# A change to a kernel

A Trainium2 kernel in raw Bass. Each change is traced through the code before it is run; then its result is given, and at the end why.

## The inputs

From the reference program:

~~~python
kernel_name = 'mk_cond_resid_d2_seqx_r2_0c5fbf'
~~~

The reference program's inputs, by name, type and shape:

~~~text
x: float32 [32, 128, 2048]
itok_B_0_7: int32 [32]
itok_B_2182_4065: int32 [32]
itok_B_78_3631: int32 [32]
_lenS: int32 [32]
L0_cond_W_sess: float32 [8, 128, 256]
L0_cond_b_sess: float32 [8, 256]
L0_cond_W2: float32 [256, 128]
L0_cond_b2: float32 [128]
L1_cond_log_dt: float32 [128]
L1_cond_C: float32 [128, 64, 2]
L1_cond_log_A_real: float32 [128, 64]
L1_cond_A_imag: float32 [128, 64]
L1_cond_D: float32 [128]
~~~

## The kernel

This version passes the check below. Parts that the changes do not touch are left out, as marked.

~~~python
import math
from contextlib import ExitStack
import concourse.bass as bass
from concourse import mybir
F32 = mybir.dt.float32
BF16 = mybir.dt.bfloat16
I32 = mybir.dt.int32
ACT = mybir.ActivationFunctionType
ALU = mybir.AluOpType
P = 128
B, CH, L = 32, 128, 2048
HID, SESS, MODES = 256, 8, 64
T = 128
SUP = 2 * T
NSUP = L // SUP
BLK = 512
NBLK = L // BLK
NPAR = 6
F, RHO, ALPHA, BETA, GAIN_D, GAIN_O = range(NPAR)
KPAD = 3 * T
LOG2E = math.log2(math.e)
LN2_HI = 0.693359375
LN2_LO = math.log(2.0) - LN2_HI
POWERS = (1.0, 16.0, float(SUP), 2.0 * SUP)
NPOW = len(POWERS)
ROUND = 1.5 * 2.0 ** 23
TWO_PI = 6.283185
def session_and_state_space_layer(nc, x, sid, seq_len, out_len, chan_count, w_sess, b_sess, w2, b2,
                                  log_dt, c_in, log_a, a_imag, d_in, out):
    ctx = ExitStack()
    with ctx:
        def sb(name, shape, dt=F32):
            return ctx.enter_context(nc.sbuf_tensor(name, shape, dt))
        def sem(name):
            return ctx.enter_context(nc.semaphore(name))
        def pair(name, shape, dt=F32, n=2):
            return [sb(f"{name}{i}", shape, dt) for i in range(n)]
        mid_dram = nc.dram_tensor("mid_scratch", [NSUP // 2, B, CH, 2 * SUP], F32, kind="Internal").ap()
        kpad_dram = nc.dram_tensor("kernel_scratch", [CH, 2, KPAD], BF16, kind="Internal").ap()
# ... lines 40 to 42 left out
        d_rows = sb("d_rows", [P, CH // 4])
        w2_raw = sb("w2_raw", [P, 2, CH])
        b2_col = sb("b2_col", [P, 1])
# ... lines 46 to 48 left out
        len_i = sb("len_i", [P, B], I32)
# ... lines 50 to 53 left out
        part = sb("part", [P, 1])
        time_row = sb("time_row", [P, L])
        sgn = sb("sgn", [P, 1])
        zeros = sb("zeros", [P, 2, T], BF16)
        onehot = sb("onehot", [SESS, B])
        ccf = sb("ccf", [P, B])
        cmask = sb("cmask", [P, B])
        lenf = sb("lenf", [P, B])
        bias = sb("bias", [P, B, 2])
        w2hi = sb("w2hi", [P, 2, CH], BF16)
        w2lo = sb("w2lo", [P, 2, CH], BF16)
        ex = [sb(f"ex{i}", [P, MODES + 1]) for i in range(4)]
# ... lines 66 to 69 left out
        l_re = sb("l_re", [P, 16, CH])
        l_im = sb("l_im", [P, 16, CH])
        z1 = sb("z1", [P, 16, CH])
        z2 = sb("z2", [P, 16, CH])
        x1 = sb("x1", [P, 16, CH])
        seed = sb("seed", [P, NPOW, CH])
        seed_re = sb("seed_re", [P, NPOW, CH])
        seed_im = sb("seed_im", [P, NPOW, CH])
        seed_t = [sb(f"seed_t{i}", [P, NPOW, CH]) for i in range(2)]
        blend_t = sb("blend_t", [P, 6, CH])
        taps = sb("taps", [P, CH // 4, 16])
        taps_half = sb("taps_half", [P, 2, CH // 4, 16], BF16)
# ... lines 82 to 85 left out
        x_hi = sb("x_hi", [P, 4, BLK], BF16)
        x_lo = sb("x_lo", [P, 4, BLK], BF16)
        w_raw = pair("w_raw", [P, HID])
        w_m = sb("w_m", [P, HID])
        w_hi = pair("w_hi", [P, HID], BF16)
        w_lo = pair("w_lo", [P, HID], BF16)
        len_col = pair("len_col", [P, 1])
        bias_col = pair("bias_col", [P, 2])
        g32 = sb("g32", [P, 2, 2, BLK])
        g_hi = pair("g_hi", [P, 2, BLK], BF16)
        g_lo = pair("g_lo", [P, 2, BLK], BF16)
        tmask = pair("tmask", [P, BLK])
        mid_m = pair("mid_m", [P, BLK])
        SLOTS, GH = 4, 2
        xt = [x_in[s // 2][:, s % 2 * 1024:s % 2 * 1024 + 1024].rearrange(
# ... lines 101 to 116 left out
        cols = pair("cols", [P, 6, GH])
        gain = sb("gain", [P, 2, P])
        y_m = pair("y_m", [P, 2, SUP])
        o_sb = pair("o_sb", [P, GH, 2, SUP])
        bank = [ctx.enter_context(nc.psum_tensor(f"bank{i}", [P, 512], F32)) for i in range(8)]
        hid_ps = [[bank[2 * i + h] for h in range(2)] for i in range(2)]
        mid_ps = [bank[4], bank[5]]
# ... lines 124 to 133 left out
        waves = sem("waves")
        to_pe = sem("to_pe")
        pe_setup = sem("pe_setup")
        tables_ready = sem("tables_ready")
        kernel_ready = sem("kernel_ready")
        kpad_out = sem("kpad_out")
        x_loaded = [[sem(f"x_loaded{i}_{j}") for j in range(2)] for i in range(2)]
        w_loaded = [sem(f"w_loaded{i}") for i in range(2)]
        w_step = sem("w_step")
        w_ready = sem("w_ready")
        x_high = sem("x_high")
        x_low = sem("x_low")
        mask_ready = sem("mask_ready")
        hid_ready = sem("hid_ready")
        gelu_done = sem("gelu_done")
        g_high = sem("g_high")
        g_low = sem("g_low")
        mid_ready = sem("mid_ready")
        mid_masked = sem("mid_masked")
# ... lines 153 to 182 left out
        block = ctx.enter_context(nc.Block())
        def wait(eng, s, value):
            if not isinstance(value, int) or value > 0:
                eng.wait_ge(s, value)
        def peeled(eng, count, body):
            body(0, True, False)
            with eng.Fori(1, count - 1) as i:
                body(i, False, False)
            body(count - 1, False, True)
        def pair_row(table, j, n, outer):
            v = table[:, :, bass.ds(j * GH, GH)].rearrange("p r g -> p g r")
            return v.unsqueeze(3).to_broadcast([P, GH, 16, n]) if outer else v.unsqueeze(2).to_broadcast([P, GH, n, 16])
        BPI = 2
        NI1 = B // BPI
        HPI = SLOTS * GH
        NI2 = CH // HPI
        PPI = SLOTS
        KA = 1024 // SUP
        @block.sync
        def _(sp):
# ... lines 203 to 210 left out
            ):
                sp.dma_start(dst, src).then_inc(params_in, 16)
            for g in range(4):
                sp.dma_start(d_rows[32 * g:32 * g + 1, :],
# ... lines 215 to 219 left out
            HALF = L // 2
            def load_half(b, s, half):
                sp.dma_start(x_in[s][:, half * HALF:(half + 1) * HALF],
                             x[bass.ds(b, 1), :, half * HALF:(half + 1) * HALF].rearrange("a c t -> (a c) t")
                             ).then_inc(x_loaded[s][half], 16)
                if half == 0:
                    session = sp.value_load(sid_row[0:1, bass.ds(b, 1)], min_val=0, max_val=SESS - 1)
                    sp.dma_start(w_raw[s][:, :], w_sess[bass.ds(session, 1), :, :].rearrange("a c h -> (a c) h")
                                 ).then_inc(w_loaded[s], 16)
# ... lines 229 to 248 left out
            def load_group(g, s):
                src = bass.AP(tensor=mid_dram.tensor, offset=0,
                              ap=[[CH * 2 * SUP, P], [2 * SUP, CH], [1, 2 * SUP]])
                sp.dma_start(xt[s][:, :, :, :].rearrange("p g a t -> p g (a t)"),
                             src[:, bass.ds(g * GH, GH), :]).then_inc(xt_loaded[s], 16)
                src = bass.AP(tensor=kpad_dram.tensor, offset=0, ap=[[1, P], [KPAD, 2 * CH], [1, SUP]])
                sp.dma_start(toep[s][:, :, :, :].rearrange("p g c t -> p (g c) t"),
                             src[:, bass.ds(g * 2 * GH, 2 * GH), :]).then_inc(toep_loaded[s], 16)
            for s in range(SLOTS):
                load_group(s, s)
            def store_pairs(i, first, last):
                for q in range(PPI):
                    j = i * PPI + q
                    sp.wait_ge(o_ready, GH * j + GH)
                    for k in range(KA):
                        c0 = k * 2 * SUP
                        sp.dma_start(out[:, bass.ds(GH * j, GH), c0:c0 + 2 * SUP],
                                     o_sb[q % 2][k * B:(k + 1) * B, :, :, :].rearrange("b g a t -> b g (a t)")
                                     ).then_inc(o_stored[q % 2], 16)
                    if not last:
                        load_group((i + 1) * SLOTS + q, q)
# ... lines 270 to 273 left out
        def _(pool):
            steps = [0]
            def link(ins):
                steps[0] += 1
                ins.then_inc(pool_step, 1)
                pool.wait_ge(pool_step, steps[0])
            for m in (ident[:, :], swap[:, :], zeros[:, :, :], taps[:, :, :]):
# ... lines 281 to 293 left out
            for m in s32:
                link(pool.memset(m[:, :, 0:B], 0.0))
            pool.drain().then_inc(consts, 1)
            def low_half(i, u):
                n, s, q = i * BPI * NBLK + u, u // NBLK % BPI, u % NBLK
                pool.wait_ge(x_high, n + 1)
                pool.tensor_tensor(x_lo[:, q, :], x_in[s][:, q * BLK:(q + 1) * BLK], x_hi[:, q, :],
                                   ALU.subtract).then_inc(x_low, 1)
            def add_x(i, u):
                n, s, q = i * BPI * NBLK + u, u // NBLK % BPI, u % NBLK
                cols = slice(q * BLK, (q + 1) * BLK)
                pool.wait_ge(mid_masked, n + 1)
                if q % 2 == 0:
                    wait(pool, mid_stored[s][q // 2], 16 * i)
                pool.tensor_tensor(
                    mid_out[s][:, cols].rearrange("p (c t) -> p c t", t=T)[:, :, T - 1::-1],
                    mid_m[u % 2][:, :].rearrange("p (c t) -> p c t", t=T),
                    x_in[s][:, cols].rearrange("p (c t) -> p c t", t=T), ALU.add).then_inc(mid_added, 1)
            low_half(0, 0)
            low_half(0, 1)
            def blocks_pool(i, first, last):
                for u in range(BPI * NBLK):
                    if not (last and u >= BPI * NBLK - 2):
                        low_half(i, u + 2)
                    if u > 0:
                        add_x(i, u - 1)
                    elif not first:
                        add_x(i - 1, BPI * NBLK - 1)
            peeled(pool, NI1, blocks_pool)
            add_x(NI1 - 1, BPI * NBLK - 1)
            def powers(j, q):
                wait(pool, e_low, j - 3)
                wait(pool, e_ready, j)
                pool.tensor_tensor(etmp[0][:, :, :, :], pair_row(l_re, j, 16, True), pair_row(z1, j, 16, False),
                                   ALU.mult).then_inc(e_step, 1)
                pool.tensor_tensor(etmp[1][:, :, :, :], pair_row(l_im, j, 16, True), pair_row(z2, j, 16, False),
                                   ALU.mult).then_inc(e_step, 1)
                pool.wait_ge(e_step, 2 * j + 2)
                pool.tensor_tensor(e32[q][:, :, :, :], etmp[0][:, :, :, :], etmp[1][:, :, :, :],
                                   ALU.add).then_inc(e_ready, 1)
            def state_low(j, q):
                pool.wait_ge(s_high, j + 1)
                pool.tensor_tensor(s_lo[q % 2][:, :, :], s32[q % 2][:, :, :], s_hi[q % 2][:, :, :],
                                   ALU.subtract).then_inc(s_low, 1)
            def add_input(h, u):
                s, g = u // GH, u % GH
                pool.wait_ge(y_masked, h + 1)
                if g == 0:
                    wait(pool, o_stored[s % 2], (h - u % (2 * GH)) // (2 * GH) * (16 * KA) if isinstance(h, int)
                         else (h - u % (2 * GH)) * (16 * KA // (2 * GH)))
                pool.tensor_tensor(
                    o_sb[s % 2][:, g, :, :].rearrange("p a (c t) -> p a c t", t=T),
                    y_m[u % 2][:, :, :].rearrange("p a (c t) -> p a c t", t=T),
                    xt[s][:, g, :, :].rearrange("p a (c t) -> p a c t", t=T)[:, :, :, T - 1::-1],
                    ALU.add).then_inc(o_ready, 1)
# ... lines 349 to 351 left out
            def pairs_pool(i, first, last):
                for q in range(PPI):
                    j = i * PPI + q
                    start = first and q == 0
                    if not start:
                        state_low(j - 1, q + 1)
                    if not (last and q >= PPI - 2):
                        powers(j + 2, (q + 2) % PPI)
                    if not start:
                        for g in range(GH):
                            add_input(GH * (j - 1) + g, (GH * (q - 1) + g) % HPI)
# ... lines 363 to 367 left out
        def _(act):
            act.wait_ge(waves_in, 1)
            act.activation(hv[4][:, :], hv[2][:, :], ACT.Sin, scale=TWO_PI).then_inc(waves, 1)
            act.activation(hv[5][:, :], hv[2][:, :], ACT.Sin, scale=TWO_PI / 2).then_inc(waves, 1)
            act.activation(hv[6][:, :], par[:, RHO, 0, :], ACT.Tanh, scale=-0.5).then_inc(waves, 1)
            act.wait_ge(waves_in, 2)
            act.activation(seed[:, :, :], seed[:, :, :], ACT.Tanh, scale=-0.5).then_inc(waves, 1)
            act.wait_ge(waves_in, 4)
            act.activation(seed_im[:, :, :], seed_im[:, :, :], ACT.Sin, scale=TWO_PI).then_inc(waves, 1)
            act.activation(seed_re[:, :, :], seed_re[:, :, :], ACT.Sin, scale=TWO_PI).then_inc(waves, 1)
            def store_kernel():
                act.wait_ge(consts, 1)
                act.dma_start(kpad_dram[:, :, 0:T - 1], zeros[:, :, 0:T - 1]).then_inc(kpad_out, 16)
                act.wait_ge(kernel_ready, 1)
                for g in range(4):
                    for half in range(2):
                        act.dma_start(bass.AP(tensor=kpad_dram.tensor, offset=(g * 32 * 2 + half) * KPAD + T - 1,
                                              ap=[[16, 16], [2 * KPAD, 32], [1, 16]]),
                                      taps_half[32 * g:32 * g + 16, half, :, :]).then_inc(kpad_out, 16)
            def gelus(i, first, last):
                for u in range(BPI * NBLK):
                    n = i * BPI * NBLK + u
                    wait(act, g_low, n - 1)
                    for h in range(2):
                        act.wait_ge(hid_ready, 2 * n + h + 1)
                        act.activation(g32[:, u % 2, h, :], hid_ps[u % 2][h][:, :], ACT.Gelu,
                                       bias=bias_col[u // NBLK][:, h:h + 1]
                                       ).then_inc(gelu_done, 1)
                    act.wait_ge(gelu_done, 2 * n + 2)
                    wait(act, mid_ready, n - 1)
                    act.activation(g_hi[u % 2][:, :, :], g32[:, u % 2, :, :], ACT.Copy).then_inc(g_high, 1)
                if first:
                    store_kernel()
            peeled(act, NI1, gelus)
            def high(dst, src, s):
                act.activation(dst, src, ACT.Copy).then_inc(s, 1)
            def state_high(j, q):
                act.wait_ge(state_ready, 4 * j + 4)
                wait(act, y_done, GH * (j - 1))
                high(s_hi[q % 2][:, :, :], s32[q % 2][:, :, :], s_high)
            def input_high(h, u):
                act.wait_ge(u_turned, h + 1)
                wait(act, y_local, h - 3)
                high(u_hi[u % 4][:, :, :], up_ps[:, :].rearrange("p (c k) -> p c k", c=2), u_high)
            def matrix_high(j):
                act.wait_ge(b_made, j + 1)
                wait(act, v_done, j)
                high(b_hi[:, :, :], bt_ps[:, :].rearrange("p (g c) -> p g c", g=GH), b_high)
            def powers_high(j, q):
                act.wait_ge(e_ready, j + 1)
                wait(act, y_done, GH * (j - 1))
                high(e_hi[q % 2][:, :, :], e32[q % 4][:, :, :, :].rearrange("p g a b -> p g (a b)"), e_high)
            def diagonals(dst, k, q, s):
                for g in range(GH):
                    act.activation(dst[:, g, :], ident[:, :], ACT.Copy, scale=cols[q % 2][:, k, g:g + 1]).then_inc(s, 1)
            def gain_diagonals(j, q):
                act.wait_ge(cols_ready, j + 1)
                wait(act, b_made, j)
                diagonals(gain, 0, q, gain_diag)
            def step_diagonals(j, q, k):
                if k == 2:
                    wait(act, state_added, 4 * (j - 1))
                    act.wait_ge(cols_ready, j + 1)
                diagonals((r_sb if k == 2 else r2_sb)[q % 2], k, q, r_diag)
# ... lines 432 to 456 left out
        def _(dve):
            done = {}
            def link(ins, s=None):
                s = s or dve_step
                done[s.name] = done.get(s.name, 0) + 1
                ins.then_inc(s, 1)
                dve.wait_ge(s, done[s.name])
            def ts(o, i, a, op0, b=None, op1=ALU.bypass, s=None):
                if b is None:
                    link(dve.tensor_scalar(o, i, a, None, op0), s)
                else:
                    link(dve.tensor_scalar(o, i, a, b, op0, op1), s)
            def tt(o, a, b, op, s=None):
                link(dve.tensor_tensor(o, a, b, op), s)
            def stt(o, a, c, op0, b, op1, s=None):
                link(dve.scalar_tensor_tensor(o, a, c, b, op0, op1), s)
            dve.wait_ge(params_in, 16 * (10 + 4 + KA))
            dve.wait_ge(consts, 1)
            link(dve.tensor_copy(onehot[:, :], sid8[:, :]))
            ts(onehot[:, :], onehot[:, :], part[0:SESS, :], ALU.is_equal, s=to_pe)
            link(dve.tensor_copy(ccf[:, :], cc_i[:, :]))
            ts(cmask[:, :], ccf[:, :], part[:, :], ALU.is_gt)
            link(dve.tensor_copy(lenf[:, :], len_i[:, :]))
            link(dve.tensor_copy(w2hi[:, :, :], w2_raw[:, :, :]))
            tt(w2lo[:, :, :], w2_raw[:, :, :], w2hi[:, :, :], ALU.subtract)
            link(dve.tensor_copy(blend_t[:, 0, 0:1], olen_i[:, :]))
# ... lines 483 to 546 left out
            ts(par[:, GAIN_O, 0, :], h_[7], -2.0, ALU.mult)
            ts(par[:, GAIN_O, 1, :], h_[7], -2.0, ALU.mult, s=to_pe)
            dve.wait_ge(pe_setup, 1)
            link(dve.tensor_copy(bias[:, :, :], bank[7][:, 0:2 * B].rearrange("p (c b) -> p b c", c=2)))
            dve.wait_ge(pe_setup, 2)
            for k in range(2):
                link(dve.tensor_copy(par_t[:, 3 * k:3 * k + 3, :],
# ... lines 554 to 574 left out
            for k in (2, 3):
                link(dve.tensor_copy(blend_t[:, 2 * k - 2, :], seed_re[:, k, :]))
                ts(blend_t[:, 2 * k - 1, :], seed_im[:, k, :], sgn[:, :], ALU.mult)
            tmp = [m[:, :].rearrange("p (r h) -> p r h", h=CH) for m in mid_out]
            def powers_of(k, re, im):
                link(dve.memset(re[:, 0, :], 1.0))
                link(dve.memset(im[:, 0, :], 0.0))
                link(dve.tensor_copy(re[:, 1, :], seed_re[:, k, :]))
                link(dve.tensor_copy(im[:, 1, :], seed_im[:, k, :]))
                for n, m in ((1, 1), (2, 2), (4, 4), (8, 7)):
                    top_re = re[:, n, :].unsqueeze(1).to_broadcast([P, m, CH])
                    top_im = im[:, n, :].unsqueeze(1).to_broadcast([P, m, CH])
                    low, new, t = slice(1, m + 1), slice(n + 1, n + m + 1), slice(0, m)
                    dve.tensor_tensor(tmp[0][:, t, :], re[:, low, :], top_re, ALU.mult)
                    tt(tmp[1][:, t, :], im[:, low, :], top_im, ALU.mult)
                    tt(re[:, new, :], tmp[0][:, t, :], tmp[1][:, t, :], ALU.subtract)
                    dve.tensor_tensor(tmp[0][:, t, :], re[:, low, :], top_im, ALU.mult)
                    tt(tmp[1][:, t, :], im[:, low, :], top_re, ALU.mult)
                    tt(im[:, new, :], tmp[0][:, t, :], tmp[1][:, t, :], ALU.add)
            powers_of(1, l_re[:, :, :], l_im[:, :, :])
            row = lambda p: p.unsqueeze(1).to_broadcast([P, 16, CH])
            dve.tensor_tensor(tmp[0], l_re[:, :, :], row(alpha), ALU.mult)
            tt(tmp[1], l_im[:, :, :], row(beta), ALU.mult)
            tt(x1[:, :, :], tmp[0], tmp[1], ALU.add)
            powers_of(0, z1[:, :, :], z2[:, :, :])
            top, low = slice(0, MODES), slice(MODES, P)
            link(dve.tensor_copy(tmp[0][low], z1[low, :, :]))
            link(dve.tensor_copy(z1[low, :, :], z2[low, :, :]))
            link(dve.tensor_copy(z2[low, :, :], tmp[0][low]))
            ts(z2[top, :, :], z2[top, :, :], -1.0, ALU.mult, s=to_pe)
            def kernel_taps():
                dve.wait_ge(pe_setup, 3)
                for g in range(4):
                    rows = slice(32 * g, 32 * g + 16)
                    link(dve.tensor_copy(taps[rows, :, :], bank[7][rows, :].rearrange("p (h r) -> p h r", r=16)))
                    one = slice(32 * g, 32 * g + 1)
                    tt(taps[one, :, 0], taps[one, :, 0], d_rows[one, :], ALU.add)
                link(dve.tensor_copy(taps_half[:, 0, :, :], taps[:, :, :]))
                tt(taps_half[:, 1, :, :], taps[:, :, :], taps_half[:, 0, :, :], ALU.subtract, s=kernel_ready)
                dve.drain().then_inc(tables_ready, 1)
            def weights(b, s):
                dve.wait_ge(w_loaded[s], w_count(b, s))
                wait(dve, hid_ready, 2 * NBLK * (b - 1))
                wait(dve, w_ready, b)
                keep = cmask[:, bass.ds(b, 1)]
                dve.tensor_scalar(w_m[:, :], w_raw[s][:, :], keep, None, ALU.mult).then_inc(w_step, 1)
                dve.tensor_copy(len_col[s][:, :], lenf[:, bass.ds(b, 1)])
                dve.tensor_copy(bias_col[s][:, :], bias[:, bass.ds(b, 1), :].rearrange("p a h -> p (a h)"))
                dve.wait_ge(w_step, 2 * b + 1)
                dve.tensor_copy(w_hi[s][:, :], w_m[:, :]).then_inc(w_step, 1)
                dve.wait_ge(w_step, 2 * b + 2)
                dve.tensor_tensor(w_lo[s][:, :], w_m[:, :], w_hi[s][:, :], ALU.subtract).then_inc(w_ready, 1)
            def w_count(b, s):
                return (b - s) * (16 // BPI) + 16
            def high_half(i, u):
                n, s, q = i * BPI * NBLK + u, u // NBLK % BPI, u % NBLK
                if q % 2 == 0:
                    dve.wait_ge(x_loaded[s][q // 2], 16 * i + 16 + 16 * (u // (BPI * NBLK)))
                wait(dve, hid_ready, 2 * n - 6)
                dve.tensor_copy(x_hi[:, q, :], x_in[s][:, q * BLK:(q + 1) * BLK]).then_inc(x_high, 1)
            def time_mask(n, u):
                cols = slice(u % NBLK * BLK, (u % NBLK + 1) * BLK)
                wait(dve, mid_masked, n - 1)
                dve.tensor_scalar(tmask[u % 2][:, :], time_row[:, cols], len_col[u // NBLK][:, :], None,
                                  ALU.is_lt).then_inc(mask_ready, 1)
            def mask_block(n, u):
                dve.wait_ge(mid_ready, n + 1)
                dve.wait_ge(mask_ready, n + 1)
                wait(dve, mid_added, n - 1)
                dve.scalar_tensor_tensor(mid_m[u % 2][:, :], mid_ps[u % 2][:, :], b2_col[:, :], tmask[u % 2][:, :],
                                         ALU.add, ALU.mult).then_inc(mid_masked, 1)
            def blocks(i, first, last):
                for u in range(BPI * NBLK):
                    n, b = i * BPI * NBLK + u, i * BPI + u // NBLK
                    if u % NBLK == NBLK - 1 and not (last and u == BPI * NBLK - 1):
                        weights(b + 1, (u // NBLK + 1) % BPI)
                    if not (last and u >= BPI * NBLK - 2):
                        high_half(i, u + 2)
                    dve.wait_ge(g_high, n + 1)
                    wait(dve, mid_ready, n - 1)
                    dve.tensor_tensor(g_lo[u % 2][:, :, :], g32[:, u % 2, :, :], g_hi[u % 2][:, :, :],
                                      ALU.subtract).then_inc(g_low, 1)
                    if not (first and u == 0):
                        mask_block(n - 1, (u - 1) % (BPI * NBLK))
                    time_mask(n, u)
                    if first and u == NBLK - 1:
                        kernel_taps()
            weights(0, 0)
            high_half(0, 0)
            high_half(0, 1)
            peeled(dve, NI1, blocks)
            mask_block(B * NBLK - 1, BPI * NBLK - 1)
            def columns(j, q):
                wait(dve, r_ready, 2 * GH * (j - 1))
                dve.tensor_copy(cols[q % 2][:, :, :], blend_t[:, :, bass.ds(GH * j, GH)]).then_inc(cols_ready, 1)
            def off_diagonals(dst, k, q, s):
                for g in range(GH):
                    dve.scalar_tensor_tensor(dst[:, g, :], swap[:, :], cols[q % 2][:, k + 1, g:g + 1], dst[:, g, :],
                                             ALU.mult, ALU.add).then_inc(s, 1)
            def gains(j, q):
                dve.wait_ge(gain_diag, GH * j + GH)
                off_diagonals(gain, 0, q, gain_ready)
            def transition(j, q, k):
                dve.wait_ge(r_diag, 2 * GH * j + k // 2 * GH)
                off_diagonals((r_sb if k == 2 else r2_sb)[q % 2], k, q, r_ready)
            def keep_states(k, j, q):
                if k == 0:
                    dve.wait_ge(v_done, j + 1)
                    wait(dve, s_low, j - 1)
                    dst, src, n = 4, 0, 3
                else:
                    dve.wait_ge(state_added, 4 * j + k)
                    dst, src, n = (k, 3 + k, 1) if k < 4 else (5, 1, 3)
                dve.tensor_copy(s32[q % 2][:, :, dst * B:(dst + n) * B],
                                v_ps[q % 2][:, :, src * B:(src + n) * B]
                                ).then_inc(state_first if k == 0 else state_ready, 1)
            def input_low(h, u):
                dve.wait_ge(u_high, h + 1)
                dve.tensor_tensor(u_lo[u % 4][:, :, :], up_ps[:, :].rearrange("p (c k) -> p c k", c=2),
                                  u_hi[u % 4][:, :, :], ALU.subtract).then_inc(u_low, 1)
            def matrix_low(j):
                dve.wait_ge(b_high, j + 1)
                dve.tensor_tensor(b_lo[:, :, :], bt_ps[:, :].rearrange("p (g c) -> p g c", g=GH), b_hi[:, :, :],
                                  ALU.subtract).then_inc(b_low, 1)
            def powers_low(j, q):
                dve.wait_ge(e_high, j + 1)
                dve.tensor_tensor(e_lo[q % 2][:, :, :], e32[q][:, :, :, :].rearrange("p g a b -> p g (a b)"),
                                  e_hi[q % 2][:, :, :], ALU.subtract).then_inc(e_low, 1)
            def mask_output(h, u):
                dve.wait_ge(y_done, h + 1)
                wait(dve, o_ready, h - 1)
                dve.tensor_tensor(y_m[u % 2][:, :, :], y_ps[u % 4][:, :].rearrange("p (a t) -> p a t", a=2),
                                  omask[:, :, :], ALU.mult).then_inc(y_masked, 1)
# ... lines 708 to 748 left out
        def _(pe):
            pe.wait_ge(to_pe, 1)
            for h in range(2):
                ins = pe.matmul(bank[7][:, h * B:(h + 1) * B], bs_raw[:, h * P:(h + 1) * P], onehot[:, :],
                                start=True, stop=True)
            ins.then_inc(pe_setup, 1)
            pe.wait_ge(to_pe, 2)
            for k in range(NPAR):
                ins = pe.transpose(bank[5 + k // 3][:, k % 3 * CH:(k % 3 + 1) * CH],
                                   par[:, k, :, :].rearrange("p a m -> p (a m)"), ident[:, :])
            ins.then_inc(pe_setup, 1)
            pe.wait_ge(to_pe, 3)
            for h in range(CH):
                g, c = h // 32, h % 32 * 16
                ins = pe.matmul(bank[7][32 * g:32 * g + 16, c:c + 16], x1[:, :, h], z1[:, :, h],
                                start=True, stop=True)
            ins.then_inc(pe_setup, 1)
            def hidden(i, n, u):
                s, q = u // NBLK, u % NBLK
                pe.wait_ge(x_low, n + 1)
                if q == 0:
                    pe.wait_ge(w_ready, i * BPI + s + 1)
                for h in range(2):
                    wait(pe, gelu_done, 2 * n - 3 + h)
                    cols = slice(h * P, (h + 1) * P)
                    o = hid_ps[u % 2][h][:, :]
                    pe.matmul(o, w_hi[s][:, cols], x_hi[:, q, :], start=True, stop=False)
                    pe.matmul(o, w_hi[s][:, cols], x_lo[:, q, :], start=False, stop=False)
                    pe.matmul(o, w_lo[s][:, cols], x_hi[:, q, :], start=False, stop=True).then_inc(hid_ready, 1)
            def project(n, u):
                pe.wait_ge(g_low, n + 1)
                wait(pe, mid_masked, n - 1)
                o = mid_ps[u % 2][:, :]
                for h in range(2):
                    pe.matmul(o, w2hi[:, h, :], g_hi[u % 2][:, h, :], start=h == 0, stop=False)
                    pe.matmul(o, w2lo[:, h, :], g_hi[u % 2][:, h, :], start=False, stop=False)
                    ins = pe.matmul(o, w2hi[:, h, :], g_lo[u % 2][:, h, :], start=False, stop=h == 1)
                ins.then_inc(mid_ready, 1)
            def blocks_pe(i, first, last):
                for u in range(BPI * NBLK):
                    n = i * BPI * NBLK + u
                    hidden(i, n, u)
                    if not (first and u == 0):
                        project(n - 1, (u - 1) % (BPI * NBLK))
            peeled(pe, NI1, blocks_pe)
            project(B * NBLK - 1, BPI * NBLK - 1)
            def three(out_, left_hi, left_lo, right_hi, right_lo, start, stop, skip=False):
                pe.matmul(out_, left_hi, right_hi, start=start, stop=False, skip_group_check=skip)
                pe.matmul(out_, left_hi, right_lo, start=False, stop=False, skip_group_check=skip)
                return pe.matmul(out_, left_lo, right_hi, start=False, stop=stop, skip_group_check=skip)
            def turn(i, h, u):
                s, g = u // GH, u % GH
                if g == 0:
                    pe.wait_ge(xt_loaded[s], 16 * i + 16)
                wait(pe, u_low, h)
                for c in range(2):
                    for a in range(2):
                        o = (c * 2 + a) * P
                        ins = pe.transpose(up_ps[:, o:o + P], xt[s][:, g, a, c * T:(c + 1) * T], ident[:, :])
                ins.then_inc(u_turned, 1)
            def input_matrices(j, q):
                pe.wait_ge(e_ready, j + 1)
                pe.wait_ge(gain_ready, GH * j + GH)
                wait(pe, b_low, j)
                for g in range(GH):
                    e = e32[q][:, g, :, :].rearrange("p a b -> p (a b)")
                    for c in range(2):
                        o = g * SUP + c * P
                        ins = pe.matmul(bt_ps[:, o:o + P], e[:, c * T:(c + 1) * T], gain[:, g, :],
                                        start=True, stop=True)
                ins.then_inc(b_made, 1)
# ... lines 820 to 858 left out
            def from_state(j, q, g):
                if g == 0:
                    pe.wait_ge(e_low, j + 1)
                    pe.wait_ge(s_low, j + 1)
                for a in range(2):
                    cols = slice(a * P, (a + 1) * P)
                    ins = three(y_ps[q % 2 * 2 + g][:, a * SUP:(a + 1) * SUP], s_hi[q % 2][:, g, cols],
                                s_lo[q % 2][:, g, cols], e_hi[q % 2][:, g, :], e_lo[q % 2][:, g, :],
                                start=False, stop=True, skip=True)
                ins.then_inc(y_done, 1)
# ... lines 869 to 904 left out
_INS = ["x", "itok_B_0_7", "itok_B_2182_4065", "itok_B_78_3631", "_lenS", "L0_cond_W_sess", "L0_cond_b_sess",
        "L0_cond_W2", "L0_cond_b2", "L1_cond_log_dt", "L1_cond_C", "L1_cond_log_A_real", "L1_cond_A_imag",
        "L1_cond_D"]
def kernel(**inputs):
# ... lines 909 to 914 left out
    for name in _INS:
        a = _np.ascontiguousarray(inputs[name])
        arrays[f"in_{name}_dram"] = a
        args.append(nc.dram_tensor(f"in_{name}_dram", a.shape, _mybir.dt.from_np(a.dtype), kind="ExternalInput").ap())
    out = nc.dram_tensor("out_dram", (B, CH, L), _mybir.dt.float32, kind="ExternalOutput").ap()
# ... lines 920 to 923 left out
~~~

## The check

Each version is built for the chip and then run in the instruction-level simulator with its race detector on. The run must end, and the outputs must be finite and agree with the reference within bounds. A version can fail by a data race, a semaphore race, a deadlock, NaN or inf, wrong values, a read of memory that it has not written, or a refusal by the build. The simulator fills memory that was never written with NaN and refuses most reads of bytes that still belong to an earlier tile.

## Change 1, to the kernel above

~~~diff
--- before.py
+++ after.py
@@ -57,9 +57,7 @@
         zeros = sb("zeros", [P, 2, T], BF16)
         onehot = sb("onehot", [SESS, B])
         ccf = sb("ccf", [P, B])
-        cmask = sb("cmask", [P, B])
-        lenf = sb("lenf", [P, B])
-        bias = sb("bias", [P, B, 2])
+        batch_t = sb("batch_t", [P, B, 4])
         w2hi = sb("w2hi", [P, 2, CH], BF16)
         w2lo = sb("w2lo", [P, 2, CH], BF16)
         ex = [sb(f"ex{i}", [P, MODES + 1]) for i in range(4)]
@@ -86,15 +84,13 @@
         x_hi = sb("x_hi", [P, 4, BLK], BF16)
         x_lo = sb("x_lo", [P, 4, BLK], BF16)
         w_raw = pair("w_raw", [P, HID])
-        w_m = sb("w_m", [P, HID])
         w_hi = pair("w_hi", [P, HID], BF16)
         w_lo = pair("w_lo", [P, HID], BF16)
-        len_col = pair("len_col", [P, 1])
-        bias_col = pair("bias_col", [P, 2])
+        batch_col = pair("batch_col", [P, 4])
         g32 = sb("g32", [P, 2, 2, BLK])
-        g_hi = pair("g_hi", [P, 2, BLK], BF16)
-        g_lo = pair("g_lo", [P, 2, BLK], BF16)
-        tmask = pair("tmask", [P, BLK])
+        g_hi = pair("g_hi", [P, 2, BLK], BF16, n=4)
+        g_lo = pair("g_lo", [P, 2, BLK], BF16, n=4)
+        tmask = pair("tmask", [P, BLK], n=4)
         mid_m = pair("mid_m", [P, BLK])
         SLOTS, GH = 4, 2
         xt = [x_in[s // 2][:, s % 2 * 1024:s % 2 * 1024 + 1024].rearrange(
@@ -117,7 +113,7 @@
         cols = pair("cols", [P, 6, GH])
         gain = sb("gain", [P, 2, P])
         y_m = pair("y_m", [P, 2, SUP])
-        o_sb = pair("o_sb", [P, GH, 2, SUP])
+        o_sb = [g32[:, i, :, :].rearrange("p g (a t) -> p g a t", a=2) for i in range(2)]
         bank = [ctx.enter_context(nc.psum_tensor(f"bank{i}", [P, 512], F32)) for i in range(8)]
         hid_ps = [[bank[2 * i + h] for h in range(2)] for i in range(2)]
         mid_ps = [bank[4], bank[5]]
@@ -134,12 +130,16 @@
         waves = sem("waves")
         to_pe = sem("to_pe")
         pe_setup = sem("pe_setup")
+        seeds_ready = sem("seeds_ready")
+        l_step = sem("l_step")
+        l_ready = sem("l_ready")
         tables_ready = sem("tables_ready")
         kernel_ready = sem("kernel_ready")
         kpad_out = sem("kpad_out")
         x_loaded = [[sem(f"x_loaded{i}_{j}") for j in range(2)] for i in range(2)]
         w_loaded = [sem(f"w_loaded{i}") for i in range(2)]
-        w_step = sem("w_step")
+        col_ready = sem("col_ready")
+        w_high = sem("w_high")
         w_ready = sem("w_ready")
         x_high = sem("x_high")
         x_low = sem("x_low")
@@ -192,8 +192,24 @@
         def pair_row(table, j, n, outer):
             v = table[:, :, bass.ds(j * GH, GH)].rearrange("p r g -> p g r")
             return v.unsqueeze(3).to_broadcast([P, GH, 16, n]) if outer else v.unsqueeze(2).to_broadcast([P, GH, n, 16])
+        def w_count(b, s):
+            return (b - s) * (16 // BPI) + 16
+        def powers_of(link, eng, k, re, im, tmp):
+            link(eng.memset(re[:, 0, :], 1.0))
+            link(eng.memset(im[:, 0, :], 0.0))
+            link(eng.tensor_copy(re[:, 1, :], seed_re[:, k, :]))
+            link(eng.tensor_copy(im[:, 1, :], seed_im[:, k, :]))
+            for n, m in ((1, 1), (2, 2), (4, 4), (8, 7)):
+                top_re = re[:, n, :].unsqueeze(1).to_broadcast([P, m, CH])
+                top_im = im[:, n, :].unsqueeze(1).to_broadcast([P, m, CH])
+                low, new, t = slice(1, m + 1), slice(n + 1, n + m + 1), slice(0, m)
+                for dst, a, b, op in ((re, top_re, top_im, ALU.subtract), (im, top_im, top_re, ALU.add)):
+                    link(eng.tensor_tensor(tmp[0][:, t, :], re[:, low, :], a, ALU.mult))
+                    link(eng.tensor_tensor(tmp[1][:, t, :], im[:, low, :], b, ALU.mult))
+                    link(eng.tensor_tensor(dst[:, new, :], tmp[0][:, t, :], tmp[1][:, t, :], op))
         BPI = 2
         NI1 = B // BPI
+        AHEAD = 3
         HPI = SLOTS * GH
         NI2 = CH // HPI
         PPI = SLOTS
@@ -294,6 +310,10 @@
             for m in s32:
                 link(pool.memset(m[:, :, 0:B], 0.0))
             pool.drain().then_inc(consts, 1)
+            pool.wait_ge(seeds_ready, 1)
+            powers_of(link, pool, 1, l_re[:, :, :], l_im[:, :, :],
+                      [g32[:, k, :, :].rearrange("p h (r c) -> p (h r) c", c=CH) for k in range(2)])
+            pool.drain().then_inc(l_ready, 1)
             def low_half(i, u):
                 n, s, q = i * BPI * NBLK + u, u // NBLK % BPI, u % NBLK
                 pool.wait_ge(x_high, n + 1)
@@ -309,18 +329,17 @@
                     mid_out[s][:, cols].rearrange("p (c t) -> p c t", t=T)[:, :, T - 1::-1],
                     mid_m[u % 2][:, :].rearrange("p (c t) -> p c t", t=T),
                     x_in[s][:, cols].rearrange("p (c t) -> p c t", t=T), ALU.add).then_inc(mid_added, 1)
-            low_half(0, 0)
-            low_half(0, 1)
+            for u in range(AHEAD):
+                low_half(0, u)
             def blocks_pool(i, first, last):
                 for u in range(BPI * NBLK):
-                    if not (last and u >= BPI * NBLK - 2):
-                        low_half(i, u + 2)
-                    if u > 0:
-                        add_x(i, u - 1)
-                    elif not first:
-                        add_x(i - 1, BPI * NBLK - 1)
+                    if not (last and u >= BPI * NBLK - AHEAD):
+                        low_half(i, u + AHEAD)
+                    if not (first and u < 2):
+                        add_x(i - 1 if u < 2 else i, (u - 2) % (BPI * NBLK))
             peeled(pool, NI1, blocks_pool)
-            add_x(NI1 - 1, BPI * NBLK - 1)
+            for u in (-2, -1):
+                add_x(NI1 - 1, BPI * NBLK + u)
             def powers(j, q):
                 wait(pool, e_low, j - 3)
                 wait(pool, e_ready, j)
@@ -384,18 +403,26 @@
                         act.dma_start(bass.AP(tensor=kpad_dram.tensor, offset=(g * 32 * 2 + half) * KPAD + T - 1,
                                               ap=[[16, 16], [2 * KPAD, 32], [1, 16]]),
                                       taps_half[32 * g:32 * g + 16, half, :, :]).then_inc(kpad_out, 16)
+            def weights_high(b, s):
+                act.wait_ge(w_loaded[s], w_count(b, s))
+                act.wait_ge(col_ready, b + 1)
+                wait(act, hid_ready, 2 * NBLK * (b - 1))
+                act.activation(w_hi[s][:, :], w_raw[s][:, :], ACT.Copy, scale=batch_col[s][:, 0:1]).then_inc(w_high, 1)
+            weights_high(0, 0)
             def gelus(i, first, last):
                 for u in range(BPI * NBLK):
                     n = i * BPI * NBLK + u
+                    if u % NBLK == 1 and not (last and u > NBLK):
+                        weights_high(i * BPI + u // NBLK + 1, (u // NBLK + 1) % BPI)
                     wait(act, g_low, n - 1)
                     for h in range(2):
                         act.wait_ge(hid_ready, 2 * n + h + 1)
                         act.activation(g32[:, u % 2, h, :], hid_ps[u % 2][h][:, :], ACT.Gelu,
-                                       bias=bias_col[u // NBLK][:, h:h + 1]
+                                       bias=batch_col[u // NBLK][:, 2 + h:3 + h]
                                        ).then_inc(gelu_done, 1)
                     act.wait_ge(gelu_done, 2 * n + 2)
-                    wait(act, mid_ready, n - 1)
-                    act.activation(g_hi[u % 2][:, :, :], g32[:, u % 2, :, :], ACT.Copy).then_inc(g_high, 1)
+                    wait(act, mid_ready, n - 3)
+                    act.activation(g_hi[u % 4][:, :, :], g32[:, u % 2, :, :], ACT.Copy).then_inc(g_high, 1)
                 if first:
                     store_kernel()
             peeled(act, NI1, gelus)
@@ -475,8 +502,8 @@
             link(dve.tensor_copy(onehot[:, :], sid8[:, :]))
             ts(onehot[:, :], onehot[:, :], part[0:SESS, :], ALU.is_equal, s=to_pe)
             link(dve.tensor_copy(ccf[:, :], cc_i[:, :]))
-            ts(cmask[:, :], ccf[:, :], part[:, :], ALU.is_gt)
-            link(dve.tensor_copy(lenf[:, :], len_i[:, :]))
+            ts(batch_t[:, :, 0], ccf[:, :], part[:, :], ALU.is_gt)
+            link(dve.tensor_copy(batch_t[:, :, 1], len_i[:, :]))
             link(dve.tensor_copy(w2hi[:, :, :], w2_raw[:, :, :]))
             tt(w2lo[:, :, :], w2_raw[:, :, :], w2hi[:, :, :], ALU.subtract)
             link(dve.tensor_copy(blend_t[:, 0, 0:1], olen_i[:, :]))
@@ -547,7 +574,7 @@
             ts(par[:, GAIN_O, 0, :], h_[7], -2.0, ALU.mult)
             ts(par[:, GAIN_O, 1, :], h_[7], -2.0, ALU.mult, s=to_pe)
             dve.wait_ge(pe_setup, 1)
-            link(dve.tensor_copy(bias[:, :, :], bank[7][:, 0:2 * B].rearrange("p (c b) -> p b c", c=2)))
+            link(dve.tensor_copy(batch_t[:, :, 2:4], bank[7][:, 0:2 * B].rearrange("p (c b) -> p b c", c=2)))
             dve.wait_ge(pe_setup, 2)
             for k in range(2):
                 link(dve.tensor_copy(par_t[:, 3 * k:3 * k + 3, :],
@@ -575,57 +602,36 @@
             for k in (2, 3):
                 link(dve.tensor_copy(blend_t[:, 2 * k - 2, :], seed_re[:, k, :]))
                 ts(blend_t[:, 2 * k - 1, :], seed_im[:, k, :], sgn[:, :], ALU.mult)
+            dve.drain().then_inc(seeds_ready, 1)
             tmp = [m[:, :].rearrange("p (r h) -> p r h", h=CH) for m in mid_out]
-            def powers_of(k, re, im):
-                link(dve.memset(re[:, 0, :], 1.0))
-                link(dve.memset(im[:, 0, :], 0.0))
-                link(dve.tensor_copy(re[:, 1, :], seed_re[:, k, :]))
-                link(dve.tensor_copy(im[:, 1, :], seed_im[:, k, :]))
-                for n, m in ((1, 1), (2, 2), (4, 4), (8, 7)):
-                    top_re = re[:, n, :].unsqueeze(1).to_broadcast([P, m, CH])
-                    top_im = im[:, n, :].unsqueeze(1).to_broadcast([P, m, CH])
-                    low, new, t = slice(1, m + 1), slice(n + 1, n + m + 1), slice(0, m)
-                    dve.tensor_tensor(tmp[0][:, t, :], re[:, low, :], top_re, ALU.mult)
-                    tt(tmp[1][:, t, :], im[:, low, :], top_im, ALU.mult)
-                    tt(re[:, new, :], tmp[0][:, t, :], tmp[1][:, t, :], ALU.subtract)
-                    dve.tensor_tensor(tmp[0][:, t, :], re[:, low, :], top_im, ALU.mult)
-                    tt(tmp[1][:, t, :], im[:, low, :], top_re, ALU.mult)
-                    tt(im[:, new, :], tmp[0][:, t, :], tmp[1][:, t, :], ALU.add)
-            powers_of(1, l_re[:, :, :], l_im[:, :, :])
-            row = lambda p: p.unsqueeze(1).to_broadcast([P, 16, CH])
-            dve.tensor_tensor(tmp[0], l_re[:, :, :], row(alpha), ALU.mult)
-            tt(tmp[1], l_im[:, :, :], row(beta), ALU.mult)
-            tt(x1[:, :, :], tmp[0], tmp[1], ALU.add)
-            powers_of(0, z1[:, :, :], z2[:, :, :])
+            powers_of(link, dve, 0, z1[:, :, :], z2[:, :, :], tmp)
             top, low = slice(0, MODES), slice(MODES, P)
             link(dve.tensor_copy(tmp[0][low], z1[low, :, :]))
             link(dve.tensor_copy(z1[low, :, :], z2[low, :, :]))
             link(dve.tensor_copy(z2[low, :, :], tmp[0][low]))
-            ts(z2[top, :, :], z2[top, :, :], -1.0, ALU.mult, s=to_pe)
-            def kernel_taps():
+            ts(z2[top, :, :], z2[top, :, :], -1.0, ALU.mult)
+            dve.wait_ge(l_ready, 1)
+            row = lambda p: p.unsqueeze(1).to_broadcast([P, 16, CH])
+            dve.tensor_tensor(tmp[0], l_re[:, :, :], row(alpha), ALU.mult)
+            tt(tmp[1], l_im[:, :, :], row(beta), ALU.mult)
+            tt(x1[:, :, :], tmp[0], tmp[1], ALU.add, s=to_pe)
+            def kernel_taps(g):
                 dve.wait_ge(pe_setup, 3)
-                for g in range(4):
-                    rows = slice(32 * g, 32 * g + 16)
-                    link(dve.tensor_copy(taps[rows, :, :], bank[7][rows, :].rearrange("p (h r) -> p h r", r=16)))
-                    one = slice(32 * g, 32 * g + 1)
-                    tt(taps[one, :, 0], taps[one, :, 0], d_rows[one, :], ALU.add)
-                link(dve.tensor_copy(taps_half[:, 0, :, :], taps[:, :, :]))
-                tt(taps_half[:, 1, :, :], taps[:, :, :], taps_half[:, 0, :, :], ALU.subtract, s=kernel_ready)
-                dve.drain().then_inc(tables_ready, 1)
-            def weights(b, s):
-                dve.wait_ge(w_loaded[s], w_count(b, s))
-                wait(dve, hid_ready, 2 * NBLK * (b - 1))
-                wait(dve, w_ready, b)
-                keep = cmask[:, bass.ds(b, 1)]
-                dve.tensor_scalar(w_m[:, :], w_raw[s][:, :], keep, None, ALU.mult).then_inc(w_step, 1)
-                dve.tensor_copy(len_col[s][:, :], lenf[:, bass.ds(b, 1)])
-                dve.tensor_copy(bias_col[s][:, :], bias[:, bass.ds(b, 1), :].rearrange("p a h -> p (a h)"))
-                dve.wait_ge(w_step, 2 * b + 1)
-                dve.tensor_copy(w_hi[s][:, :], w_m[:, :]).then_inc(w_step, 1)
-                dve.wait_ge(w_step, 2 * b + 2)
-                dve.tensor_tensor(w_lo[s][:, :], w_m[:, :], w_hi[s][:, :], ALU.subtract).then_inc(w_ready, 1)
-            def w_count(b, s):
-                return (b - s) * (16 // BPI) + 16
+                rows, one = slice(32 * g, 32 * g + 16), slice(32 * g, 32 * g + 1)
+                link(dve.tensor_copy(taps[rows, :, :], bank[7][rows, :].rearrange("p (h r) -> p h r", r=16)))
+                tt(taps[one, :, 0], taps[one, :, 0], d_rows[one, :], ALU.add)
+                if g == 3:
+                    link(dve.tensor_copy(taps_half[:, 0, :, :], taps[:, :, :]))
+                    tt(taps_half[:, 1, :, :], taps[:, :, :], taps_half[:, 0, :, :], ALU.subtract, s=kernel_ready)
+                    dve.drain().then_inc(tables_ready, 1)
+            def batch_columns(b, s):
+                wait(dve, mask_ready, NBLK * (b - 1))
+                dve.tensor_copy(batch_col[s][:, :], batch_t[:, bass.ds(b, 1), :].rearrange("p a c -> p (a c)")
+                                ).then_inc(col_ready, 1)
+            def weights_low(b, s):
+                dve.wait_ge(w_high, b + 1)
+                dve.scalar_tensor_tensor(w_lo[s][:, :], w_raw[s][:, :], batch_col[s][:, 0:1], w_hi[s][:, :],
+                                         ALU.mult, ALU.subtract).then_inc(w_ready, 1)
             def high_half(i, u):
                 n, s, q = i * BPI * NBLK + u, u // NBLK % BPI, u % NBLK
                 if q % 2 == 0:
@@ -634,36 +640,43 @@
                 dve.tensor_copy(x_hi[:, q, :], x_in[s][:, q * BLK:(q + 1) * BLK]).then_inc(x_high, 1)
             def time_mask(n, u):
                 cols = slice(u % NBLK * BLK, (u % NBLK + 1) * BLK)
-                wait(dve, mid_masked, n - 1)
-                dve.tensor_scalar(tmask[u % 2][:, :], time_row[:, cols], len_col[u // NBLK][:, :], None,
+                wait(dve, mid_masked, n - 3)
+                dve.tensor_scalar(tmask[u % 4][:, :], time_row[:, cols], batch_col[u // NBLK][:, 1:2], None,
                                   ALU.is_lt).then_inc(mask_ready, 1)
             def mask_block(n, u):
                 dve.wait_ge(mid_ready, n + 1)
                 dve.wait_ge(mask_ready, n + 1)
                 wait(dve, mid_added, n - 1)
-                dve.scalar_tensor_tensor(mid_m[u % 2][:, :], mid_ps[u % 2][:, :], b2_col[:, :], tmask[u % 2][:, :],
+                dve.scalar_tensor_tensor(mid_m[u % 2][:, :], mid_ps[u % 2][:, :], b2_col[:, :], tmask[u % 4][:, :],
                                          ALU.add, ALU.mult).then_inc(mid_masked, 1)
             def blocks(i, first, last):
                 for u in range(BPI * NBLK):
                     n, b = i * BPI * NBLK + u, i * BPI + u // NBLK
-                    if u % NBLK == NBLK - 1 and not (last and u == BPI * NBLK - 1):
-                        weights(b + 1, (u // NBLK + 1) % BPI)
-                    if not (last and u >= BPI * NBLK - 2):
-                        high_half(i, u + 2)
+                    next_batch = (b + 1, (u // NBLK + 1) % BPI)
                     dve.wait_ge(g_high, n + 1)
-                    wait(dve, mid_ready, n - 1)
-                    dve.tensor_tensor(g_lo[u % 2][:, :, :], g32[:, u % 2, :, :], g_hi[u % 2][:, :, :],
+                    wait(dve, mid_ready, n - 3)
+                    dve.tensor_tensor(g_lo[u % 4][:, :, :], g32[:, u % 2, :, :], g_hi[u % 4][:, :, :],
                                       ALU.subtract).then_inc(g_low, 1)
-                    if not (first and u == 0):
-                        mask_block(n - 1, (u - 1) % (BPI * NBLK))
+                    if not (last and u >= NBLK):
+                        if u % NBLK == 0:
+                            batch_columns(*next_batch)
+                        if u % NBLK == 1:
+                            weights_low(*next_batch)
+                    if not (first and u < 2):
+                        mask_block(n - 2, (u - 2) % (BPI * NBLK))
                     time_mask(n, u)
-                    if first and u == NBLK - 1:
-                        kernel_taps()
-            weights(0, 0)
+                    if not (last and u >= BPI * NBLK - AHEAD):
+                        high_half(i, u + AHEAD)
+                    if first and u >= NBLK:
+                        kernel_taps(u - NBLK)
+            batch_columns(0, 0)
             high_half(0, 0)
-            high_half(0, 1)
+            weights_low(0, 0)
+            for u in range(1, AHEAD):
+                high_half(0, u)
             peeled(dve, NI1, blocks)
-            mask_block(B * NBLK - 1, BPI * NBLK - 1)
+            for u in (-2, -1):
+                mask_block(B * NBLK + u, BPI * NBLK + u)
             def columns(j, q):
                 wait(dve, r_ready, 2 * GH * (j - 1))
                 dve.tensor_copy(cols[q % 2][:, :, :], blend_t[:, :, bass.ds(GH * j, GH)]).then_inc(cols_ready, 1)
@@ -757,12 +770,13 @@
                 ins = pe.transpose(bank[5 + k // 3][:, k % 3 * CH:(k % 3 + 1) * CH],
                                    par[:, k, :, :].rearrange("p a m -> p (a m)"), ident[:, :])
             ins.then_inc(pe_setup, 1)
-            pe.wait_ge(to_pe, 3)
-            for h in range(CH):
-                g, c = h // 32, h % 32 * 16
-                ins = pe.matmul(bank[7][32 * g:32 * g + 16, c:c + 16], x1[:, :, h], z1[:, :, h],
-                                start=True, stop=True)
-            ins.then_inc(pe_setup, 1)
+            def kernel_products():
+                pe.wait_ge(to_pe, 3)
+                for h in range(CH):
+                    g, c = h // 32, h % 32 * 16
+                    ins = pe.matmul(bank[7][32 * g:32 * g + 16, c:c + 16], x1[:, :, h], z1[:, :, h],
+                                    start=True, stop=True)
+                ins.then_inc(pe_setup, 1)
             def hidden(i, n, u):
                 s, q = u // NBLK, u % NBLK
                 pe.wait_ge(x_low, n + 1)
@@ -780,18 +794,21 @@
                 wait(pe, mid_masked, n - 1)
                 o = mid_ps[u % 2][:, :]
                 for h in range(2):
-                    pe.matmul(o, w2hi[:, h, :], g_hi[u % 2][:, h, :], start=h == 0, stop=False)
-                    pe.matmul(o, w2lo[:, h, :], g_hi[u % 2][:, h, :], start=False, stop=False)
-                    ins = pe.matmul(o, w2hi[:, h, :], g_lo[u % 2][:, h, :], start=False, stop=h == 1)
+                    pe.matmul(o, w2hi[:, h, :], g_hi[u % 4][:, h, :], start=h == 0, stop=False)
+                    pe.matmul(o, w2lo[:, h, :], g_hi[u % 4][:, h, :], start=False, stop=False)
+                    ins = pe.matmul(o, w2hi[:, h, :], g_lo[u % 4][:, h, :], start=False, stop=h == 1)
                 ins.then_inc(mid_ready, 1)
             def blocks_pe(i, first, last):
                 for u in range(BPI * NBLK):
                     n = i * BPI * NBLK + u
                     hidden(i, n, u)
-                    if not (first and u == 0):
-                        project(n - 1, (u - 1) % (BPI * NBLK))
+                    if first and u == 1:
+                        kernel_products()
+                    if not (first and u < 2):
+                        project(n - 2, (u - 2) % (BPI * NBLK))
             peeled(pe, NI1, blocks_pe)
-            project(B * NBLK - 1, BPI * NBLK - 1)
+            for u in (-2, -1):
+                project(B * NBLK + u, BPI * NBLK + u)
             def three(out_, left_hi, left_lo, right_hi, right_lo, start, stop, skip=False):
                 pe.matmul(out_, left_hi, right_hi, start=start, stop=False, skip_group_check=skip)
                 pe.matmul(out_, left_hi, right_lo, start=False, stop=False, skip_group_check=skip)
~~~

### Trace

1. The diff, hunk by hunk.
- `cmask`, `lenf`, `bias` become `batch_t` [P, B, 4]; `len_col`, `bias_col` become `batch_col` [P, 4]; `w_m` goes.
- `g_hi`, `g_lo`, `tmask` grow to four slots.
- `o_sb` becomes two views of `g32`.
- `w_step` goes; `seeds_ready`, `l_step`, `l_ready`, `col_ready`, `w_high` come.
- `powers_of` is shared. Pool builds `l_re`, `l_im` with `g32` as scratch; DVE builds `z1`, `z2`, then `x1`.
- Pool: `low_half` runs 3 ahead, `add_x` 2 behind.
- ACT: `weights_high` is new, and the `g_hi` wait is `mid_ready, n - 3`.
- DVE: `batch_columns`, `weights_low`, `mask_block` 2 behind, `high_half` 3 ahead, `kernel_taps(g)` at u = 4..7.
- PE: `kernel_products` after `hidden` of block 1, `project` 2 behind.

2. Space. Three doubled pairs add 4096 B each, 12288 B. `o_sb` returns 8192 B and `w_m` 1024 B; the columns add 8 B. The net is about 3 KiB per partition. Some allocations are left out, so the total cannot be formed.

3. Views. `g32[:, k, :, :]` holds 2·512 floats, so "p h (r c) -> p (h r) c" gives 8 contiguous rows of 128. The largest `m` in `powers_of` is 8, so `slice(0, 8)` fits. For `o_sb`, 512 = 2·256 gives [P, 2, 2, 256], the old shape.

4. Are Pool's inputs written? `seed_re` and `seed_im` are finished by linked DVE steps before `dve.drain().then_inc(seeds_ready, 1)`. Pool links every step through `pool_step`, then raises `l_ready`. DVE waits for it before reading `l_re`. Neither waits on the other in a cycle: DVE raises `seeds_ready` first. The operands are fp32 SBUF, legal for Pool. Each core reads its own partitions, and the links satisfy the Trainium skill's GPSIMD warning about consecutive Pool instructions anyway.

5. Does ACT write `g32` while Pool uses it as scratch? The first Gelu waits for `hid_ready` 1, and `hidden` waits for `x_low` 1, which Pool raises after all of `powers_of`. Closed.

6. `x1` now comes after `z1`, `z2`. PE waits for `to_pe` 3: onehot, par, then `x1`, so three increments still. `z1` is final by then. The unlinked `tmp[0]` write is followed by the linked `tmp[1]` write before `x1` reads; the skill's VectorE page says one intervening DVE op or a semaphore removes the stale read. `alpha` and `beta` are defined in lines left out; nothing printed shows them inside `z1` or `z2`.

7. `batch_col`. `batch_columns(b+1)` overwrites batch b-1's slot at block 4b. `mask_ready` 4b covers the masks up to 4b-1. `g_high` 4b+1 implies every Gelu of batch b-1. The old weight reads precede `w_ready`, hence `hidden`, hence that `g_high`. Does `time_mask` read the column too soon on the same engine? For b = 0 DVE passes `w_high` 1 in `weights_low`, and ACT raised that after `col_ready` 1. For later batches `weights_low` at u % 4 == 1 does it, three blocks before first use. ACT itself waited for `col_ready` before its Gelu bias. All closed.

8. Weights. `weights_high` at n = 4b+1 waits for `w_loaded`, `col_ready` b+2 and `hid_ready` 8b, which is blocks 0..4b-1, so slot readers from batch b-1 are finished. `weights_low` waits for `w_high` b+2, matching weights 0..b+1. It computes `w_raw*keep - w_hi`, the same residual. PE's `w_ready` wait covers both halves. Last trip: ACT issues only at u = 1 and DVE only below u = 4; batch 31 is the final one on both. The reload of `w_raw[s]` comes with `load_half`; its waits are in left-out `store_halves` lines. `w_ready` precedes any `mid_added` of that batch, so a wait on either suffices.

9. Four slots. Block n reuses the slot of n-4. `project(n-4)` raises `mid_ready` to n-3: matches both waits. `tmask` waits `mid_masked` n-3: matches. The loop has 8 blocks, so `u % 4` continues across trips. For n = 8, u = 0: slot 0, waits at 5, block 4 done. `g32[u % 2]` is protected by `g_low` n-1, i.e. block n-2.

10. x slots. `high_half` for block n waits `hid_ready` 2n-6, which is block n-4 done. At DVE step 5 it reads block 8 from `x_in[0]`, requiring a reload after `add_x` of blocks 0 and 1; Pool does block 1 at its step 3. At step 7 block 10 needs `add_x` of block 3, done at Pool step 5. At step 11 block 14 needs block 7, Pool step 9. Always two steps of slack.

11. Deadlock across the lag? PE runs `hidden(m+2)` then `project(m)`. `hidden(m+2)` needs `high_half(m+2)`, DVE step m-1, which needs at most `mask_block(m-3)`, hence `project(m-3)`, issued after `hidden(m-1)`. `project(m)` needs `mid_masked` m-1, from DVE step m, needing `g_high` m+1 and `project(m-2)`. DVE step n's `mask_block(n-2)` needs `mid_added` n-3, Pool step n-2, after `low_half(n+1)`, whose `high_half` ran in DVE step n-2. Every dependency points backwards.

12. Ends. First trip: `mask_block`, `project` and `add_x` skip u < 2. Last: blocks 126 and 127 are drained with u = 6, 7 on DVE and PE; Pool gives `add_x(15, 6)` and `add_x(15, 7)`. Counts reach 128. Middle: u = 0, i = 1 gives `add_x(0, 6)`, n = 6, with `16 * i` at 0. Correct.

13. Kernel taps. `kernel_products` sits after `hidden` block 1; `to_pe` 3 was raised in DVE's setup before `high_half`, so it is already there. Bank 7's bias was copied before that `to_pe`. DVE reads bank 7 after `pe_setup` 3 at u = 4..7. ACT waits for `kernel_ready` only after `g_high` 8; DVE's u = 7 needs `g_high` 8, `mid_ready` 6 and a reload by sync, none of which needs later ACT work. Closed. Later consumers of `tables_ready` are in left-out lines.

14. `o_sb` on `g32`. Pool's `add_input` runs after its last `add_x`, which waited `mid_masked` 128, implying `mid_ready`, `g_low` and `g_high` 128. The last readers of `g32` are done. `o_stored` still guards reuse by the DMAs.

15. Values and layout. `batch_t` columns are mask, length, bias 0, bias 1, and the readers take 0, 1 and 2+h. A ScalarE Copy with a [P, 1] scale into bf16 is an ordinary SBUF operand form. `l_step` is unused and harmless.

16. No fault follows from the printed lines. The riskiest new access is Pool's scratch and the later output in `g32`; the `x_low` wait in `hidden` closes the first, and `mid_masked` in the last `add_x` closes the second. The remaining doubt lies in left-out aliases and the unseen space total. The forecast is a pass.

Verdict before the run: it passes the check (chance of passing: 86 in 100).

### Result

The version passed the check.

## Why change 1 passed

A near version failed with a data race:

~~~text
RaceCondition: Single-core race (core 0)
WRITE(batch_col0) without proper synchronization with prior op READ(batch_col0) which is DVE instruction #155, but this WRITE is only synchronized with DVE instructions through #149.
Prior Instruction I-2033 : DVE TensorScalarPtr out=[dt.float32@tmask3_set:[[512, 128], [1, 512]]] in=[dt.float32@time_row_set+1536:[[2048, 128], [1, 512]], dt.float32@batch_col0_set+1:[[4, 128], [1, 1]]] op0=AluOpType.is_lt reverse0=False op1=AluOpType.bypass reverse1=False apply_transpose=False is_tensor_scalar_addr=False is_scalar_tensor_tensor=False is_tensor_tensor_scan=False negate_second_output=False  update:S[mask_ready]++1
[cut]
~~~

From that version to this one:

~~~diff
--- before.py
+++ after.py
@@ -626,4 +626,5 @@
                     dve.drain().then_inc(tables_ready, 1)
             def batch_columns(b, s):
+                wait(dve, mask_ready, NBLK * (b - 1))
                 dve.tensor_copy(batch_col[s][:, :], batch_t[:, bass.ds(b, 1), :].rearrange("p a c -> p (a c)")
                                 ).then_inc(col_ready, 1)
~~~

The easiest place to break is the reuse of the two `batch_col` slots. At DVE block 4, `batch_columns(2, 0)` overwrites `batch_col0`, which `time_mask` of blocks 0 to 3 reads through `batch_col[u // NBLK][:, 1:2]`.

The ACT readers and `weights_low` of batch 0 are ordered by `g_high` 5, waited for earlier in that block. The mask of block 3 is not: the latest DVE instruction that block 4's chain needs is the `g_lo` subtraction of block 2, through ACT's wait for `g_low` 3. `mask_block` at block 3 waits only for `mask_ready` 2.

The added `wait(dve, mask_ready, NBLK * (b - 1))` gives 4 for b = 2, so masks 0 to 3 have completed. Generally it gives 4(b - 1), the masks through the last block of batch b - 2, the slot's previous owner.

The near version lacks only that line. Its message names a read of `batch_col0` at offset 1 into `tmask3`, from time offset 1536 = 3·512: the mask of block 3, DVE instruction #155. The write was ordered only through #149.

The deciding rule comes from the message: the detector wants proper synchronization, such as a wait or an explicit drain, for a write after a read even on one engine. In the old kernel, `weights` rewrote `len_col[s]` after waiting for `hid_ready`, at block 3 of the batch between. The chip effect of the near version was not run.

The trace in hindsight. The forecast was right. Step 7 decided it: "`mask_ready` 4b covers the masks up to 4b-1" is exactly the wait whose absence failed in the near version. With batch b + 1 written, `NBLK * (b + 1 - 1)` is 4b, and the ACT and weight readers are closed through `g_high` 4b + 1.

One detail of step 3 is false: the largest `m` in `powers_of` is 7, from the pair `(8, 7)`, so the widest scratch slice is `slice(0, 7)`. It still fits the 8 rows, and the conclusion stands.

Steps 2, 6, 8, 10 and 13 leaned partly on left-out lines: the space total, `alpha` and `beta`, the reload waits and the `tables_ready` consumers. The pass settles these for the build and simulator only. Step 16 ranked the `g32` reuse as riskiest, while the near run shows the column reuse as the line that fails when its wait is dropped.

To carry over. When per-batch columns are merged into a two-slot buffer and refilled at a new point, list every reader of the old slot, including those on the writing engine, and find for the last one on each engine a wait or an explicit drain that covers it.
